# A change to a kernel

A Trainium2 kernel in Tile for eight cores. Each change is traced through the code before it is run; then its result is given, and at the end why.

## The inputs

From the reference program:

~~~python
kernel_name = 'mk_adaln_d1_jaxref_r8_5e7944'
~~~

The reference program's inputs, by name, type and shape, before any split over the cores:

~~~text
L0_attn_x: bfloat16 [16, 512, 128]
L0_attn_w_qkv: bfloat16 [3072, 128]
L0_attn_w_out: bfloat16 [128, 1024]
L0_ffn_Wqkv: bfloat16 [384, 128]
L0_ffn_bqkv: bfloat16 [384]
L0_ffn_Wo: bfloat16 [128, 128]
L0_ffn_bo: bfloat16 [128]
L0_ffn_g1: bfloat16 [128]
L0_ffn_be1: bfloat16 [128]
L0_ffn_g2: bfloat16 [128]
L0_ffn_be2: bfloat16 [128]
L0_ffn_Wg: bfloat16 [8, 128]
L0_ffn_W1: bfloat16 [8, 128, 512]
L0_ffn_b1: bfloat16 [8, 512]
L0_ffn_W2: bfloat16 [8, 512, 128]
L0_ffn_b2: bfloat16 [8, 128]
L0_c: bfloat16 [16, 128]
L0_wmod: bfloat16 [128, 768]
~~~

## The kernel

This version passes the check below. Parts that the changes do not touch are left out, as marked.

~~~python
from concourse import mybir
import concourse.bass as bass
import numpy as np
import ml_dtypes
from concourse.kernels.custom_comms.mesh import tile_mesh_allgather_device
BF = mybir.dt.bfloat16
F32 = mybir.dt.float32
A = mybir.AluOpType
F = mybir.ActivationFunctionType
NPBF = ml_dtypes.bfloat16
def input_shard_spec():
    return {}
def _pos(i):
    return (i % 8) * 4 + i // 8
def _tables():
    inv = 1.0 / 10000.0 ** (np.arange(0, 64, 2) / 64.0)
    rt = np.zeros((128, 96, 128), np.float32)
    for blk in range(3):
        for i in range(32):
            ang = (32 * blk + _pos(i)) * inv
            cs, sn = np.cos(ang), np.sin(ang)
            r = np.zeros((64, 64))
# ... lines 23 to 32 left out
        for tau in range(2):
# ... lines 34 to 50 left out
    ident = np.eye(128, dtype=np.float32)
    bm = (np.arange(128)[:, None] // 16 == np.arange(128)[None, :] // 16).astype(np.float32)
# ... lines 53 to 56 left out
    dm1 = np.tile((np.eye(8) - 1.0).reshape(1, 64), (128, 1)).astype(np.float32)
    bfc = np.concatenate([bm, sel.reshape(128, 128), dm1, m64, m32, sel4], axis=1).astype(NPBF)
    iota = np.tile(np.arange(8, dtype=np.float32), (128, 4))
    f32c = np.concatenate([ident, iota], axis=1).astype(np.float32)
    return rt.astype(NPBF), m.astype(NPBF), ident.astype(NPBF), bfc, selt.reshape(128, 2048).astype(NPBF), f32c
def kernel(tc, ins, outs):
# ... lines 63 to 73 left out
    BIAS = 0.8
    def pick(ca, cd):
        if load[0] + ca * BIAS <= load[1] + cd:
            load[0] += ca * BIAS
            return "a"
        load[1] += cd
        return "d"
    def evac(out, in_, n=512, eng=None):
        if (eng or pick(n / 1.2 + 55, n / 0.96 + 65)) == "a":
            return s.activation(out, in_, F.Copy)
        return v.tensor_copy(out, in_)
    def urgent(gen, off=400):
        while True:
            with tc.high_priority(offset=off):
                try:
                    next(gen)
                except StopIteration:
                    return
            yield
# ... lines 93 to 98 left out
    ):
        def bw(shape, dt=F32):
            return ba(shape, dt)
        def ba(shape, dt=F32):
            return ps.tile(shape, dt, name="ba", bufs=5)
        def bo(shape, dt=F32):
            return ba(shape, dt)
        def bm(shape, dt=F32):
            return ps.tile(shape, dt, name="bm", bufs=3)
        with tc.block(name="main", schedule_with_timeline_sim=True):
            x = ins["L0_attn_x"]
            wqkv = ins["L0_attn_w_qkv"]
            xs = cst.tile([128, 3, 512], BF, name="xs")
            def load_x(blk):
                t0 = (pid * 64 + 480) % 512 if blk == 0 else pid * 64 + 32 * (blk - 1)
                nc.sync.dma_start(out=xs[:, blk, :], in_=x[:, bass.ds(t0, 32), :].rearrange("b (th tl) c -> th b (tl c)", tl=4))
            rt = {}
            def load_rt(blk):
                rt[blk] = big.tile([128, 32, 128], BF, name=f"rt{blk}", tag="rt", bufs=3)
                nc.sync.dma_start(out=rt[blk][:], in_=d_rt[:, 32 * blk:32 * blk + 32, :])
            c_t = cst.tile([16, 128], BF, name="c_t")
            wkn = big.tile([128, 8, 128], BF, name="wkn", tag="PG", bufs=8)
            wqn = big.tile([128, 8, 128], BF, name="wqn", tag="PG", bufs=8)
            wvn = big.tile([128, 8, 128], BF, name="wvn", tag="PG", bufs=8)
            won = big.tile([128, 1024], BF, name="won", tag="PG", bufs=8)
            identt = cst.tile([128, 128], BF, name="identt")
            ident = identt[:]
            wmod = cst.tile([128, 768], BF, name="wmod")
            bfc = cst.tile([128, 580], BF, name="bfc")
# ... lines 128 to 143 left out
            eps5 = cst.tile([128, 1], F32, name="eps5")
            g.memset(eps5[:], 1e-5)
            eps6 = cst.tile([128, 1], F32, name="eps6")
            g.memset(eps6[:], 1e-6)
            ones4 = cst.tile([4, 128], BF, name="ones4")
            g.memset(ones4[:], 1.0)
            zer = cst.tile([1, 512], BF, name="zer")
            g.memset(zer[:], 0.0)
            ones1 = cst.tile([1, 128], BF, name="ones1")
            g.memset(ones1[:], 1.0)
            mask = cst.tile([128, 2, 32], BF, name="mask")
# ... lines 155 to 161 left out
            selt_t = cst.tile([128, 1024], BF, name="selt_t")
            nc.sync.dma_start(out=selt_t[:], in_=d_selt[:, 0:1024])
            sel8_t = cst.tile([8, 1024], BF, name="sel8_t")
# ... lines 165 to 167 left out
            f32c = cst.tile([128, 160], F32, name="f32c")
# ... lines 169 to 171 left out
            fqkv = cst.tile([128, 3, 128], BF, name="fqkv")
            nc.sync.dma_start(out=fqkv[:], in_=ins["L0_ffn_Wqkv"][:].rearrange("(j p) c -> p j c", p=128))
            fwo = cst.tile([128, 128], BF, name="fwo")
            nc.sync.dma_start(out=fwo[:], in_=ins["L0_ffn_Wo"][:, :])
            rows = cst.tile([1, 5, 128], BF, name="rows")
            for i, n in enumerate(("bo", "g1", "be1", "g2", "be2")):
                g.dma_start(out=rows[0:1, i, :], in_=ins["L0_ffn_" + n][:].unsqueeze(0))
            bq = cst.tile([3, 128], BF, name="bq")
            g.dma_start(out=bq[:], in_=ins["L0_ffn_bqkv"][:].rearrange("(j p) -> j p", p=128))
            wg = cst.tile([8, 128], BF, name="wg")
            g.dma_start(out=wg[:], in_=ins["L0_ffn_Wg"][:, :])
            b1t = cst.tile([8, 512], BF, name="b1t")
            g.dma_start(out=b1t[:], in_=ins["L0_ffn_b1"][:, :])
            b2t = cst.tile([8, 128], BF, name="b2t")
            g.dma_start(out=b2t[:], in_=ins["L0_ffn_b2"][:, :])
            with tc.high_priority():
                pt = bm([128, 16], BF)
                pe.transpose(pt[:], c_t[:], ident[0:16, 0:16])
                sg = cst.tile([128, 5, 16], F32, name="sg")
# ... lines 191 to 198 left out
                silT = cst.tile([128, 2, 8, 16], BF, name="silT")
                sgb = sg[:, 0].unsqueeze(1).to_broadcast([128, 8, 16])
                v.tensor_copy(silT[:, 0], sgb)
                v.tensor_tensor(silT[:, 1], sgb, silT[:, 0], op=A.subtract)
# ... lines 203 to 207 left out
                modb = cst.tile([128, 2, 128], BF, name="modb")
                v.tensor_scalar(modb[:, 1], pm[0][:, 1], 1.0, None, op0=A.add)
                v.tensor_copy(modb[:, 0], pm[0][:, 0])
            modf = cst.tile([128, 2, 128], F32, name="modf")
            modg = cst.tile([128, 2, 128], F32, name="modg")
            tmpg = cst.tile([128, 2, 128], F32, name="tmpg")
            def mods_rest():
                v.tensor_copy(modf[:, 0], pm[1][:, 0])
                v.tensor_scalar(modf[:, 1], pm[1][:, 1], 1.0, None, op0=A.add)
                for i in range(2):
                    v.tensor_scalar(tmpg[:, i], pm[i][:, 2], 0.0, 2.0, op0=A.is_ge, op1=A.mult)
                    v.tensor_copy(modg[:, i], pm[i][:, 2])
                v.scalar_tensor_tensor(modg[:], modg[:], -1.0, modg[:], op0=A.mult, op1=A.max)
                v.tensor_scalar(modg[:], modg[:], 0.25, None, op0=A.max)
                v.scalar_tensor_tensor(modg[:], tmpg[:], -1.0, modg[:], op0=A.add, op1=A.mult)
            def bcn(ap, n):
                return ap.unsqueeze(1).to_broadcast([128, n, 128])
            def ln_rstd(src, n):
                st = wk.tile([128, 4, 6], F32, name="st", bufs=4)
                mv = wk.tile([128, 4, 2], F32, name="mv", bufs=4)
                for k in range(n):
                    v.bn_stats(st[:, k], src[:, k])
                for k in range(n):
                    v.bn_aggr(mv[:, k], st[:, k])
                rs = wk.tile([128, 4], F32, name="rs", bufs=4)
                s.activation(rs[:, 0:n], mv[:, 0:n, 1], F.Ln, bias=eps5[:, 0:1])
                s.activation(rs[:, 0:n], rs[:, 0:n], F.Exp, scale=-0.5)
                return mv, rs
            hT = cst.tile([128, 16, 96], BF, name="hT")
            def prep(blk):
                xv = xs[:, blk, :].rearrange("p (k c) -> p k c", k=4)
                mv, rs = ln_rstd(xv, 4)
                h = wk.tile([128, 4, 128], BF, name="h")
                for k in range(4):
                    v.tensor_scalar(h[:, k], xv[:, k], mv[:, k, 0:1], rs[:, k:k + 1], op0=A.subtract, op1=A.mult)
                ve = v if blk == 1 else g
                ve.tensor_tensor(h[:], h[:], bcn(modb[:, 1], 4), op=A.mult)
                ve.tensor_tensor(h[:], h[:], bcn(modb[:, 0], 4), op=A.add)
                ss = wk.tile([128, 4], F32, name="ss")
                junk = wk.tile([128, 128], BF, name="junk", bufs=1)
                jnk2 = wk.tile([128, 128], BF, name="jnk2", bufs=1)
# ... lines 249 to 258 left out
                for k in range(4):
                    pe.transpose(p[:, k], h[:, k], ident)
                evac(hT[:, :, 32 * blk:32 * blk + 32], p[:].rearrange("p a (t b) -> p b (a t)", b=16))
            wqT = cst.tile([128, 1024], BF, name="wqT")
            wkT = cst.tile([128, 1024], BF, name="wkT")
            def wtrans(src, dst, eng):
                p = ba([128, 8, 128], BF)
                for j in range(8):
                    pe.transpose(p[:, j], src[:, j], ident)
                dv = dst[:].rearrange("c (p j) -> c j p", j=8)
                evac(dv, p[:], 1024, eng=eng)
            woT = big.tile([128, 8, 128], BF, name="woT", tag="PG", bufs=8)
            Mh = cst.tile([128, 2, 8, 128], BF, name="Mh")
            def prep_M():
                p = ba([128, 8, 128], BF)
                for j in range(8):
                    pe.transpose(p[:, j], won[:, j * 128:(j + 1) * 128], ident)
                evac(woT[:, 0:4], p[:, 0:4])
                evac(woT[:, 4:8], p[:, 4:8])
                yield
                for hf in range(2):
                    q = [ba([128, 4, 128]) for _ in range(2)]
                    for c in range(4):
                        for par in range(2):
                            pr = slice(par * 64, par * 64 + 64)
                            pe.matmul(q[par][:, c], wvn[pr, hf * 4 + c], woT[pr, hf * 4 + c], start=True, stop=True)
                    for par in range(2):
                        evac(Mh[:, par, hf * 4:hf * 4 + 4], q[par][:])
                    yield
            LIM = 80.0
            esc = cst.tile([128, 2], F32, name="esc")
            oks = cst.tile([128, 2], F32, name="oks")
            gsum = cst.tile([128, 20], F32, name="gsum")
            gsb = cst.tile([128, 20], BF, name="gsb")
            badi = cst.tile([1, 1], mybir.dt.int32, name="badi")
            def squares(p, n, col):
                for c in range(n):
                    jk = wk.tile([128, 128], BF, name="junk", bufs=1)
                    s.activation(jk[:], p[:, c], F.Square, accum_out=gsum[:, col + c:col + c + 1])
            def flag(ok, n, col, scale):
                okb = wk.tile([4, 1], BF, name="okb", bufs=1)
                v.tensor_copy(okb[0:n], ok)
                p = bm([128, 1])
                pe.matmul(p[:], ones4[0:n], okb[0:n], start=True, stop=True)
                v.tensor_scalar(esc[:, col:col + 1], p[:], float(n), scale, op0=A.is_equal, op1=A.mult)
                v.tensor_scalar(oks[:, col:col + 1], p[:], float(n), None, op0=A.is_equal)
            def guard_attn():
                fs = wk.tile([2, 16], F32, name="fs", bufs=1)
                for t, wT in enumerate((wkT, wqT)):
                    p = ba([128, 8, 64])
                    for h in range(16):
                        w = wT[:, h * 64:h * 64 + 64]
                        pe.matmul(p[(h % 2) * 64:(h % 2) * 64 + 64, h // 2], w, w, start=True, stop=True)
                    G = wk.tile([128, 8, 64], BF, name="p2", bufs=1)
                    s.activation(G[:], p[:], F.Copy)
                    p2 = [ba([128, 8, 64]) for _ in range(2)]
                    for h in range(16):
                        r = slice((h % 2) * 64, (h % 2) * 64 + 64)
                        pe.matmul(p2[h % 2][r, h // 2], G[r, h // 2], G[r, h // 2], start=True, stop=True)
                    sq = wk.tile([128, 512], BF, name="yTf", bufs=1)
                    for hh in range(2):
                        r = slice(hh * 64, hh * 64 + 64)
                        s.activation(sq[r], p2[hh][r].rearrange("p a b -> p (a b)"), F.Square)
                    p = bm([2, 8, 64])
                    pe.matmul(p[:], sel[:, 0, 0:2], sq[:], start=True, stop=True)
                    v.tensor_reduce(fs[:, t * 8:t * 8 + 8], p[:], mybir.AxisListType.X, A.add)
                    yield
                pr = wk.tile([2, 8], F32, name="pr", bufs=1)
                v.tensor_tensor(pr[:], fs[:, 0:8], fs[:, 8:16], op=A.mult)
                v.tensor_scalar(pr[:], pr[:], (LIM / 16.0) ** 8, None, op0=A.is_le)
                ok = wk.tile([2, 1], F32, name="oka", bufs=1)
                v.tensor_reduce(ok[:], pr[:], mybir.AxisListType.X, A.min)
                flag(ok[:], 2, 0, 0.125)
                yield
            def guard_ffn():
                p = bm([128, 2, 128])
                for j in range(2):
                    pe.matmul(p[:, j], fqT[:, j], fqT[:, j], start=True, stop=True)
                G = wk.tile([128, 4, 128], BF, name="p2", bufs=1)
                v.tensor_tensor(G[:, 0:2], p[:], bcn(m32, 2), op=A.mult)
                p = bm([128, 2, 128])
                for j in range(2):
                    pe.matmul(p[:, j], G[:, j], G[:, j], start=True, stop=True)
                v.tensor_copy(G[:, 2:4], p[:])
                yield
                p = bm([128, 2, 128])
                for j in range(2):
                    pe.matmul(p[:, j], G[:, 2 + j], G[:, 2 + j], start=True, stop=True)
                squares(p, 2, 16)
                v.tensor_tensor(gsum[:, 18:20], fbf[:], fbf[:], op=A.mult)
                v.tensor_copy(gsb[:, 16:20], gsum[:, 16:20])
                p = bm([4, 4])
                pe.matmul(p[:], sel4, gsb[:, 16:20], start=True, stop=True)
                lf = wk.tile([4, 4], F32, name="lf", bufs=1)
                s.activation(lf[:], p[:], F.Ln, bias=eps5[0:4, 0:1])
                s.activation(lf[:, 0:2], lf[:, 0:2], F.Exp, scale=1.0 / 16)
                s.activation(lf[:, 2:4], lf[:, 2:4], F.Exp, scale=0.5)
                yield
                mm = wk.tile([128, 2], F32, name="mm", bufs=1)
                v.tensor_reduce(mm[:], modf[:], mybir.AxisListType.X, A.max, apply_absolute_value=True)
                p = bm([2, 128])
                pe.transpose(p[:], mm[:], idf)
                m1 = wk.tile([2, 1], F32, name="m1", bufs=1)
                v.tensor_reduce(m1[:], p[:], mybir.AxisListType.X, A.max)
                m1b = wk.tile([2, 1], BF, name="m1b", bufs=1)
                v.tensor_scalar(m1b[:], m1[:], 1.005 * float(np.sqrt(128.0)), None, op0=A.mult)
                p = bm([4, 1])
                pe.matmul(p[:], ones4[0:2, 0:4], m1b[:], start=True, stop=True)
                nrm = wk.tile([4, 1], F32, name="nrm", bufs=1)
                v.tensor_copy(nrm[:], p[:])
                u = wk.tile([4, 3], F32, name="u", bufs=1)
                v.scalar_tensor_tensor(u[:, 0:2], lf[:, 0:2], nrm[:, 0:1], lf[:, 2:4], op0=A.mult, op1=A.add)
                v.tensor_tensor(u[:, 2:3], u[:, 0:1], u[:, 1:2], op=A.mult)
                v.tensor_scalar(u[:, 2:3], u[:, 2:3], LIM * float(np.sqrt(32.0)), None, op0=A.is_le)
                flag(u[:, 2:3], 4, 1, float(1.0 / np.sqrt(32.0)))
                v.tensor_tensor(oks[0:1, 0:1], oks[0:1, 0:1], oks[0:1, 1:2], op=A.mult)
                v.tensor_scalar(badi[:], oks[0:1, 0:1], -1.0, 1.0, op0=A.mult, op1=A.add)
                yield
            def exp_true_max(sc, dst, bias, halves, scale):
                n = 128 // halves
                for j in range(4):
                    cp = wk.tile([128, 128], F32, name="yTf", bufs=1)
                    v.tensor_copy(cp[:], sc[:, j * 128:(j + 1) * 128])
                    T = ba([128, 128])
                    pe.transpose(T[:], cp[:], idf)
                    ts = wk.tile([128, 128], F32, name="ts", bufs=1)
                    v.tensor_tensor(ts[:], T[:], bias, op=A.add)
                    mx = wk.tile([128, 2], F32, name="mm", bufs=1)
                    v.tensor_reduce(mx[:, 0:halves], ts[:].rearrange("p (h k) -> p h k", h=halves), mybir.AxisListType.X, A.max)
                    for hh in range(halves):
                        v.tensor_scalar(ts[:, hh * n:(hh + 1) * n], ts[:, hh * n:(hh + 1) * n], mx[:, hh:hh + 1], None, op0=A.subtract)
                    T = ba([128, 128])
                    pe.transpose(T[:], ts[:], idf)
                    s.activation(dst[:, j * 128:(j + 1) * 128], T[:], F.Exp, scale=scale)
            def mask_bias(src):
                p = bm([128, 128], BF)
                pe.transpose(p[:], src, ident)
                bias = wk.tile([128, 128], F32, name="bias", bufs=1)
                v.tensor_scalar(bias[:], p[:], -1.0, 30000.0, op0=A.add, op1=A.mult)
                return bias
            safe = False
            Kr = big.tile([128, 128, 96], BF, name="Kr", tag="Kr", bufs=1)
            Qr = big.tile([128, 128, 64], BF, name="Qr", tag="Qr", bufs=1)
            rr2 = [0]
            def bk(shape, wide):
                rr2[0] += 1
                return ((bw, ba, bw, ba, ba)[rr2[0] % 5] if wide else bw)(shape)
            raws = {}
            def proj(nm, blk, wide):
                wT = wkT if nm == "k" else wqT
                raw = raws[nm, blk] = big.tile([128, 32, 8, 16], BF, name="raw", tag="raw", bufs=2)
                for c in range(8):
                    p = bk([128, 512], wide)
                    pe.matmul(p[:], wT[:, c * 128:(c + 1) * 128], hT[:, :, 32 * blk:32 * blk + 32], start=True, stop=True)
                    evac(raw[:, :, c, :], p[:].rearrange("p (b i) -> p i b", b=16))
                    yield
            def rot(nm, blk, wide):
                dst, t0 = (Kr, 32 * blk) if nm == "k" else (Qr, 32 * (blk - 1))
                raw = raws[nm, blk]
                for i4 in range(8):
                    p = bk([128, 4, 128], wide)
                    for i in range(4):
                        pe.matmul(p[:, i], rt[blk][:, i4 * 4 + i, :], raw[:, i4 * 4 + i].rearrange("p c b -> p (c b)"), start=True, stop=True)
                    evac(dst[:, :, t0 + i4 * 4:t0 + i4 * 4 + 4], p[:].rearrange("p i n -> p n i"))
                    yield
            Zt = {}
            Rt = [cst.tile([128, 128], BF, name=f"R{i}") for i in range(4)]
            for t in Rt:
                g.memset(t[:], 0.0)
            def attention(tau):
                xk = wk.tile([128, 8, 128], BF, name="xk")
                p = ba([128, 8, 128], BF)
                for bp in range(8):
                    for b2 in range(2):
                        pe.transpose(p[b2 * 64:b2 * 64 + 64, bp], hT[:, 2 * bp + b2, 32 * tau:32 * tau + 64], ident)
                evac(xk[:, 0:4], p[:, 0:4])
                evac(xk[:, 4:8], p[:, 4:8])
                yield
                Zs = Zt[tau] = big.tile([128, 16, 512], BF, name="Zs", bufs=1)
                zv = Zs[:].rearrange("p h (i b) -> p h i b", b=16)
                mk = mask[:, tau, :].unsqueeze(1).to_broadcast([128, 16, 32])
                P, R = {}, {}
                if safe:
                    mk4 = wk.tile([128, 4, 32], BF, name="mk4", bufs=1)
                    v.tensor_copy(mk4[:], mask[:, tau, :].unsqueeze(1).to_broadcast([128, 4, 32]))
                    bias = mask_bias(mk4[:].rearrange("p a q -> p (a q)"))
                def scores(gq):
                    sc = [ba([128, 2, 256]) for _ in range(2)]
                    PG = big.tile([128, 2, 512], BF, name="PG", tag="PG", bufs=8)
                    for par in range(2):
                        P[gq, par] = PG[:, par].rearrange("p (b n) -> p b n", b=2)
                    for bpl in range(2):
                        for c in range(8):
                            for par in range(2):
                                for b2 in range(2):
                                    b = 4 * gq + 2 * bpl + b2
                                    pr = slice(par * 64, par * 64 + 64)
                                    pe.matmul(
                                        sc[par][b2 * 64:b2 * 64 + 64, bpl, c * 32:c * 32 + 32],
                                        Kr[pr, c * 16 + b, 32 * tau:32 * tau + 64],
                                        Qr[pr, c * 16 + b, 32 * tau:32 * tau + 32],
                                        start=True, stop=True,
                                    )
                        if bpl == 0:
                            yield
                    for par in range(2):
                        sv = sc[par][:].rearrange("p b n -> p (b n)")
                        if safe:
                            exp_true_max(sv, PG[:, par], bias[:], 2, 0.125)
                        else:
                            s.activation(PG[:, par], sv, F.Exp, scale=esc[:, 0:1])
                        load[0] += 480
                    for par in range(2):
                        pv = PG[:, par].rearrange("p (a q) -> p a q", q=32)
                        (v if par == 0 else g).tensor_tensor(pv, pv, mk, op=A.mult)
                    yield
                def sums(gq):
                    S = ba([16, 128])
                    gi = 0
                    for par in range(2):
                        for bpl in range(2):
                            for qq in range(2):
                                pe.matmul(S[:], sel[:, gi], P[gq, par][:, bpl, qq * 128:qq * 128 + 128], start=gi == 0, stop=gi == 7)
                                gi += 1
                    R[gq] = Rt[gq]
                    Rl = wk.tile([16, 128], F32, name="Rl")
                    s.activation(Rl[:], S[:], F.Ln)
                    s.activation(R[gq][0:16], Rl[:], F.Exp, scale=-1.0)
                    load[0] += 350
                    yield
                def norm(gq):
                    for par in range(2):
                        rb = ba([128, 512])
                        for j in range(4):
                            pe.matmul(rb[:, j * 128:j * 128 + 128], selt[:, par * 4 + j], R[gq][:], start=True, stop=True)
                        pv = P[gq, par].rearrange("p b n -> p (b n)")
                        v.tensor_tensor(pv, pv, rb[:], op=A.mult)
                        load[1] += 600
                        yield
                def mix(gq):
                    for bpl in range(2):
                        bp = 2 * gq + bpl
                        z = [ba([128, 2, 256]) for _ in range(2)]
                        for par in range(2):
                            for b2 in range(2):
                                pr = slice(b2 * 64, b2 * 64 + 64)
                                pe.matmul(z[b2][:, par], xk[pr, bp], P[gq, par][pr, bpl], start=True, stop=True)
                        for b2 in range(2):
                            evac(zv[:, :, :, 2 * bp + b2], z[b2][:].rearrange("p a (h i) -> p (a h) i", i=32),
                                 eng="ad"[b2] if gq == 3 else None)
                        yield
                for st in (scores(0), scores(1), sums(0), scores(2), norm(0), sums(1), mix(0), scores(3), norm(1), sums(2),
                           mix(1), norm(2), sums(3), mix(2), norm(3), mix(3)):
                    yield from st
            fqT = cst.tile([128, 3, 128], BF, name="fqT")
            fwoT = cst.tile([128, 128], BF, name="fwoT")
            wgT = cst.tile([128, 8], F32, name="wgT")
            b1T = cst.tile([128, 8, 4], F32, name="b1T")
            fbf = cst.tile([128, 2], F32, name="fbf")
            fbv = cst.tile([128, 1], BF, name="fbv")
            bias_o = cst.tile([1, 128], BF, name="bias_o")
            bcs = cst.tile([128, 4, 128], F32, name="bcs")
            b2s = cst.tile([8, 2, 128], BF, name="b2s")
            w1 = big.tile([128, 8, 512], BF, name="w1", tag="rt", bufs=3)
            w2 = big.tile([128, 8, 4, 128], BF, name="w2", tag="rt", bufs=3)
            def load_w():
                nc.sync.dma_start(out=w1[:], in_=ins["L0_ffn_W1"][:].rearrange("e c f -> c e f"))
                nc.sync.dma_start(out=w2[:], in_=ins["L0_ffn_W2"][:].rearrange("e (p k) c -> p e k c", k=4))
            def prep_ffn():
                load_w()
                p = bm([128, 4, 128], BF)
                for j in range(3):
                    pe.transpose(p[:, j], fqkv[:, j], ident)
                pe.transpose(p[:, 3], fwo[:], ident)
                v.tensor_copy(fqT[:], p[:, 0:3])
                v.tensor_copy(fwoT[:], p[:, 3])
                yield
                p = bm([128, 48], BF)
                for k in range(4):
                    pe.transpose(p[:, 8 * k:8 * k + 8], b1t[:, k:512:4], ident[0:8, 0:8])
                pe.transpose(p[:, 32:40], wg[:], ident[0:8, 0:8])
                pe.transpose(p[:, 40:43], bq[:], ident[0:3, 0:3])
                v.tensor_copy(b1T[:], p[:, 0:32].rearrange("p (k e) -> p e k", e=8))
                v.tensor_copy(wgT[:], p[:, 32:40])
                v.tensor_copy(fbf[:], p[:, 40:42])
                v.tensor_copy(fbv[:], p[:, 42:43])
                p = bm([1, 128])
                pe.matmul(p[:], fbv[:], fwoT[:], start=True, stop=False)
                pe.matmul(p[:], ones1[0:1, 0:1], rows[0:1, 0, :], start=False, stop=True)
                v.tensor_copy(bias_o[:], p[:])
                yield
                p = bm([128, 4, 128])
                pe.matmul(p[:].rearrange("p a b -> p (a b)"), ones1[:], rows[0:1, 1:5, :].rearrange("o a b -> o (a b)"), start=True, stop=True)
                v.tensor_copy(bcs[:, 0:2], p[:, 0:2])
                v.tensor_tensor(bcs[:, 2:4], p[:, 2:4], bcn(modg[:, 1], 2), op=A.mult)
                yield
            x2t, yt, x2g = {}, {}, {}
            def affine(out, src, mv, rs, gain, shift, n):
                for k in range(n):
                    v.scalar_tensor_tensor(out[:, k], src[:, k], mv[:, k, 0:1], gain, op0=A.subtract, op1=A.mult)
                    v.scalar_tensor_tensor(out[:, k], out[:, k], rs[:, k:k + 1], shift, op0=A.mult, op1=A.add)
            def ffn_attn(tau):
                Zs = Zt[tau]
                xv = xs[:, tau + 1, :].rearrange("p (k c) -> p k c", k=4)
                po = bm([128, 4, 128])
                for k in range(4):
                    for h in range(16):
                        pe.matmul(po[:, k], Zs[:, h, k * 128:(k + 1) * 128], Mh[:, h // 8, h % 8], start=h == 0, stop=h == 15)
                    yield
                x2 = x2t[tau] = wk.tile([128, 4, 128], F32, name="x2")
                y = yt[tau] = wk.tile([128, 4, 128], F32, name="y")
                v.tensor_tensor(x2[:], po[:], bcn(modg[:, 0], 4), op=A.mult)
                v.tensor_tensor(x2[:], x2[:], xv, op=A.add)
                mv, rs = ln_rstd(x2, 4)
                yield
                h2 = wk.tile([128, 4, 128], F32, name="h2", bufs=1)
                affine(h2, x2, mv, rs, modf[:, 1], modf[:, 0], 4)
                yield
                p = bm([128, 512])
                for k in range(4):
                    pe.transpose(p[:, k * 128:(k + 1) * 128], h2[:, k], idf)
                h2T = wk.tile([128, 512], BF, name="h2T", bufs=1)
                evac(h2T[:], p[:], 512, eng="a")
                yield
                qk = wk.tile([128, 2, 512], BF, name="qk", bufs=1)
                p = [bm([128, 512]) for _ in range(2)]
                for j in range(2):
                    pe.matmul(p[j][:], fqT[:, j], h2T[:], start=True, stop=True)
                s.activation(qk[:, 0], p[0][:], F.Identity, bias=fbf[:, 0:1])
                v.tensor_scalar(qk[:, 1], p[1][:], fbf[:, 1:2], None, op0=A.add)
                yield
                vv = wk.tile([128, 4, 4, 33], BF, name="vv", bufs=1)
                g.memset(vv[:, :, :, 32:33], 1.0)
                p = bm([128, 4, 128])
                for k in range(4):
                    pe.matmul(p[:, k], h2T[:, k * 128:(k + 1) * 128], fqT[:, 2], start=True, stop=True)
                evac(vv[:, :, :, 0:32].rearrange("p k h d -> p (k h) d"), p[:].rearrange("p k (h d) -> p (k h) d", d=32), 512)
                yield
                p2 = wk.tile([128, 4, 4, 128], BF, name="p2", bufs=1)
                if safe:
                    bias = mask_bias(bmask)
                for h in range(4):
                    sc = bm([128, 4, 128])
                    for k in range(4):
                        pr = slice(h * 32, h * 32 + 32)
                        pe.matmul(sc[:, k], qk[pr, 1, k * 128:(k + 1) * 128], qk[pr, 0, k * 128:(k + 1) * 128], start=True, stop=True,
                                  tile_position=(h * 32, 0))
                    if safe:
                        exp_true_max(sc[:].rearrange("p k q -> p (k q)"), p2[:, h].rearrange("p k q -> p (k q)"), bias[:], 1, float(1.0 / np.sqrt(32.0)))
                    else:
                        s.activation(p2[:, h], sc[:], F.Exp, scale=esc[:, 1:2])
                    v.tensor_tensor(p2[:, h], p2[:, h], bcn(bmask, 4), op=A.mult)
                    yield
                o = wk.tile([128, 4, 4, 32], BF, name="o", bufs=1)
                for hf in range(2):
                    rr = wk.tile([128, 8, 1], F32, name="rr")
                    p = bm([128, 8, 33])
                    for k in range(2):
                        for h in range(4):
                            pe.matmul(p[:, k * 4 + h], p2[:, h, hf * 2 + k], vv[:, hf * 2 + k, h], start=True, stop=True)
                    v.reciprocal(rr[:], p[:, :, 32:33])
                    v.tensor_tensor(o[:, hf * 2:hf * 2 + 2].rearrange("p k h d -> p (k h) d"), p[:, :, 0:32], rr[:].to_broadcast([128, 8, 32]), op=A.mult)
                    yield
                p = bm([128, 512], BF)
                for k in range(4):
                    pe.transpose(p[:, k * 128:(k + 1) * 128], o[:, k].rearrange("p h d -> p (h d)"), ident)
                oT = wk.tile([128, 512], BF, name="oT", bufs=1)
                evac(oT[:], p[:], 512, eng="a")
                yield
                p = bm([128, 4, 128])
                pe.matmul(p[:], ones1[:], bias_o[:].unsqueeze(1).to_broadcast([1, 4, 128]), start=True, stop=False)
                for k in range(4):
                    pe.matmul(p[:, k], oT[:, k * 128:(k + 1) * 128], fwoT[:], start=False, stop=k == 3)
                v.tensor_tensor(y[:], p[:], h2[:], op=A.add)
                mv, rs = ln_rstd(y, 4)
                yield
                affine(y, y, mv, rs, bcs[:, 0], bcs[:, 1], 4)
                g.tensor_tensor(x2[:], x2[:], bcn(bcs[:, 3], 4), op=A.add)
                yield
            ohTt, ohbc, yTt, acct = {}, {}, {}, {}
            def route(tau):
                y = yt[tau]
                p = bm([128, 512])
                for k in range(4):
                    pe.transpose(p[:, k * 128:(k + 1) * 128], y[:, k], idf)
                yTf = wk.tile([128, 512], F32, name="yTf", bufs=1)
                v.tensor_copy(yTf[:], p[:])
                yT = yTt[tau] = wk.tile([128, 512], BF, name="yT")
                s.activation(yT[:], p[:], F.Copy)
                yield
                lg = bm([128, 4, 8])
                for k in range(4):
                    pe.matmul(lg[:, k], yTf[:, k * 128:(k + 1) * 128], wgT[:], start=True, stop=True)
                mx = wk.tile([128, 4, 8], F32, name="mx")
                ix = wk.tile([128, 4, 8], mybir.dt.uint32, name="ix")
                for k in range(4):
                    v.max(mx[:, k], lg[:, k])
                for k in range(4):
                    v.max_index(ix[:, k], mx[:, k], lg[:, k])
                ohb = wk.tile([128, 4, 8], BF, name="ohb")
                v.tensor_tensor(ohb[:], iota, ix[:, :, 0:1].to_broadcast([128, 4, 8]), op=A.is_equal)
                yield
                p = bm([8, 512], BF)
                for k in range(4):
                    pe.transpose(p[:, k * 128:(k + 1) * 128], ohb[:, k], ident)
                ohT = wk.tile([8, 512], BF, name="ohT")
                v.tensor_copy(ohT[:], p[:])
                ohTt[tau] = ohT
                ohd = tc.dram_tile([8, 512], BF, name=f"ohd{tau}")
                ohbc[tau] = big.tile([128, 8, 512], BF, name=f"ohbc{tau}", tag="rt" if tau == 0 else "raw", bufs=3 if tau == 0 else 2)
                nc.sync.dma_start(out=ohd, in_=ohT[:])
                nc.sync.dma_start(out=ohbc[tau][:], in_=ohd.unsqueeze(0).to_broadcast([128, 8, 512]))
                yield
            def prep_moe():
                rb = cst.tile([128, 4, 8, 8], BF, name="rbm")
                for k in range(4):
                    v.scalar_tensor_tensor(rb[:, k], b1T[:, :, k].unsqueeze(2).to_broadcast([128, 8, 8]), 0.0,
                                           dm1, op0=A.max, op1=A.mult)
                p = bm([8, 128])
                for k in range(4):
                    for e in range(8):
                        pe.matmul(p[:], rb[:, k, e], w2[:, e, k], start=k + e == 0, stop=k + e == 10)
                b2f = cst.tile([8, 128], F32, name="b2f")
                v.tensor_tensor(b2f[:], p[:], b2t[:], op=A.add)
                v.tensor_copy(b2s[:, 0], b2f[:])
                v.tensor_tensor(b2s[:, 1], b2f[:], b2s[:, 0], op=A.subtract)
                yield
            def moe(tau):
                po = bo([128, 4, 128])
                pe.matmul(po[:].rearrange("p k c -> p (k c)"), zer[:, 0:128], zer[:], start=True, stop=False)
                for k in range(4):
                    for hl in range(2):
                        pe.matmul(po[:, k], ohTt[tau][:, k * 128:(k + 1) * 128], b2s[:, hl], start=False, stop=False)
                for e in range(8):
                    ym = wk.tile([128, 512], BF, name="ym", bufs=2)
                    if e < 3:
                        with tc.high_priority(offset=300):
                            p = bk([128, 512], False)
                            pe.matmul(p[:], sel8[:, e], ohTt[tau][:], start=True, stop=True)
                            v.tensor_tensor(ym[:], yTt[tau][:], p[:], op=A.mult)
                    else:
                        (v if e % 2 == 0 else g).tensor_tensor(ym[:], yTt[tau][:], ohbc[tau][:, e], op=A.mult)
                    hh = wk.tile([128, 4, 512], BF, name="hh", bufs=3)
                    for f in range(4):
                        p = bk([128, 512], tau == 1)
                        pe.matmul(p[:], w1[:, e, f:512:4], ym[:], start=True, stop=True)
                        bias = b1T[:, e, f:f + 1]
                        if pick(570, 660) == "a":
                            s.activation(hh[:, f], p[:], F.Relu, bias=bias)
                        else:
                            v.tensor_scalar(hh[:, f], p[:], bias, 0.0, op0=A.add, op1=A.max)
                        yield
                    for k in range(4):
                        for f in range(4):
                            pe.matmul(po[:, k], hh[:, f, k * 128:(k + 1) * 128], w2[:, e, f], start=False, stop=e == 7 and f == 3 and k == 3)
                    yield
                acc = acct[tau] = wk.tile([128, 4, 128], F32, name="acc")
                v.tensor_tensor(acc[:], po[:], yt[tau][:], op=A.add)
                yield
            def finish(tau):
                acc = acct[tau]
                mv, rs = ln_rstd(acc, 4)
                yield
                parts = 1 if tau == 0 else 2
                if tau == 0:
                    nm = wk.tile([128, 4], F32, name="nm", bufs=1)
                    v.scalar_tensor_tensor(nm[:], mv[:, :, 0], -1.0, rs[:], op0=A.mult, op1=A.mult)
                n = 4 // parts
                for hf in range(parts):
                    zo = cst.tile([128, n, 128], BF, name=f"zo{tau}{hf}")
                    for k in range(n):
                        kk = hf * n + k
                        if tau == 0:
                            s.activation(acc[:, kk], acc[:, kk], F.Identity, bias=nm[:, kk:kk + 1], scale=rs[:, kk:kk + 1])
                            continue
                        v.scalar_tensor_tensor(acc[:, kk], acc[:, kk], mv[:, kk, 0:1], bcs[:, 2], op0=A.subtract, op1=A.mult)
                        v.scalar_tensor_tensor(zo[:, k], acc[:, kk], rs[:, kk:kk + 1], x2t[tau][:, kk], op0=A.mult, op1=A.add)
                    if tau == 0:
                        g.tensor_tensor(acc[:], acc[:], bcn(bcs[:, 2], 4), op=A.mult)
                        g.tensor_tensor(zo[:], acc[:], x2t[tau][:], op=A.add)
                    tag = "Kr" if tau == 0 else ("Qr", "raw")[hf]
                    ev = big.tile([128, 8, n * 128], BF, name=f"ev{tau}{hf}", tag=tag, bufs=2 if tag == "raw" else 1)
                    tile_mesh_allgather_device(tc, ev[:], zo[:].rearrange("p k c -> p (k c)"), "R p f -> S p R f", replica_groups=[list(range(8))])
                    o = outs[0].rearrange("b (r t th tl) c -> t th b r tl c", t=2, tl=4, th=8)[tau]
                    nc.sync.dma_start(out=o[:, :, :, hf * n:(hf + 1) * n, :].rearrange("th b r tl c -> th b r (tl c)"), in_=ev[:])
                    yield
            def run(*gens):
                live = [[gen, w] for gen, w in gens]
                while live:
                    for it in list(live):
                        for _ in range(it[1]):
                            try:
                                next(it[0])
                            except StopIteration:
                                live.remove(it)
                                break
            def chain(*gens):
                for gen in gens:
                    yield from gen
            def both(a, b):
                live = [a, b]
                while live:
                    for it in list(live):
                        try:
                            next(it)
                            yield
                        except StopIteration:
                            live.remove(it)
            def alt(*gens):
                live = list(gens)
                while live:
                    for it in list(live):
                        try:
                            next(it)
                            yield
                        except StopIteration:
                            live.remove(it)
            def alt(*gens):
                live = list(gens)
                while live:
                    for it in list(live):
                        try:
                            next(it)
                            yield
                        except StopIteration:
                            live.remove(it)
            def go(*gens):
                for gen in gens:
                    for _ in gen:
                        pass
            def run_steps(gen, n):
                for _ in range(n):
                    next(gen)
            wtrans(wkn, wkT, "a")
            prep(1)
            wtrans(wqn, wqT, "a")
            go(guard_attn())
            k1 = proj("k", 1, True)
            run_steps(k1, 3)
            prep(0)
            mods_rest()
            go(k1)
            prep(2)
            go(alt(rot("k", 1, True), proj("q", 1, True)))
            go(alt(rot("q", 1, True), proj("k", 0, True)))
            run((alt(rot("k", 0, True), proj("k", 2, True)), 1), (prep_M(), 1))
            run((attention(0), 1), (chain(alt(rot("k", 2, False), proj("q", 2, False)), rot("q", 2, False), prep_ffn(), guard_ffn()), 1))
            run((urgent(chain(ffn_attn(0), route(0)), 1500), 1), (attention(1), 1))
            go(prep_moe())
            run((moe(0), 1), (urgent(chain(ffn_attn(1), route(1)), 1500), 1))
            run((moe(1), 2), (finish(0), 1))
            run((finish(1), 1))
        bad = nc.values_load(badi[0:1, 0:1], min_val=0, max_val=1)
        with tc.If(bad == 1):
            safe = True
            for blk in range(3):
                load_rt(blk)
            Kr = big.tile([128, 128, 96], BF, name="Kr", tag="Kr", bufs=1)
            Qr = big.tile([128, 128, 64], BF, name="Qr", tag="Qr", bufs=1)
            for nm, blk in (("k", 0), ("k", 1), ("k", 2), ("q", 1), ("q", 2)):
                go(proj(nm, blk, True), rot(nm, blk, True))
            w1 = big.tile([128, 8, 512], BF, name="w1", tag="rt", bufs=3)
            w2 = big.tile([128, 8, 4, 128], BF, name="w2", tag="rt", bufs=3)
            load_w()
            for tau in range(2):
                go(attention(tau), ffn_attn(tau), route(tau), moe(tau), finish(tau))
~~~

## The check

Each version is built for the chip and then run in the instruction-level simulator with its race detector on. The run must end, and the outputs must be finite and agree with the reference within bounds. A version can fail by a data race, a semaphore race, a deadlock, NaN or inf, wrong values, a read of memory that it has not written, or a refusal by the build. The simulator fills memory that was never written with NaN and refuses most reads of bytes that still belong to an earlier tile. Tile gives a tile its slot at its first write; tiles of one tag take their slots in the order in which the code first writes them, while other ready work may be reordered; a deadlock over slots is found when the kernel is built.

## Change 1, to the kernel above

~~~diff
--- before.py
+++ after.py
@@ -421,7 +421,11 @@
                         pe.matmul(p[:, i], rt[blk][:, i4 * 4 + i, :], raw[:, i4 * 4 + i].rearrange("p c b -> p (c b)"), start=True, stop=True)
                     evac(dst[:, :, t0 + i4 * 4:t0 + i4 * 4 + 4], p[:].rearrange("p i n -> p n i"))
                     yield
-            Zt = {}
+            aTt = {}
+            BIG = 65536.0
+            gaT = cst.tile([128, 16], F32, name="gaT")
+            nbm = cst.tile([128, 128], BF, name="nbm")
+            nmk = cst.tile([128, 32], BF, name="nmk")
             Rt = [cst.tile([128, 128], BF, name=f"R{i}") for i in range(4)]
             for t in Rt:
                 g.memset(t[:], 0.0)
@@ -434,8 +438,8 @@
                 evac(xk[:, 0:4], p[:, 0:4])
                 evac(xk[:, 4:8], p[:, 4:8])
                 yield
-                Zs = Zt[tau] = big.tile([128, 16, 512], BF, name="Zs", bufs=1)
-                zv = Zs[:].rearrange("p h (i b) -> p h i b", b=16)
+                aT = aTt[tau] = wk.tile([128, 32, 16], F32, name="aT")
+                Zg = {}
                 mk = mask[:, tau, :].unsqueeze(1).to_broadcast([128, 16, 32])
                 P, R = {}, {}
                 if safe:
@@ -496,6 +500,7 @@
                         load[1] += 600
                         yield
                 def mix(gq):
+                    Zg[gq] = big.tile([128, 16, 32, 4], BF, name="Zg", tag="Zg", bufs=3)
                     for bpl in range(2):
                         bp = 2 * gq + bpl
                         z = [ba([128, 2, 256]) for _ in range(2)]
@@ -504,11 +509,19 @@
                                 pr = slice(b2 * 64, b2 * 64 + 64)
                                 pe.matmul(z[b2][:, par], xk[pr, bp], P[gq, par][pr, bpl], start=True, stop=True)
                         for b2 in range(2):
-                            evac(zv[:, :, :, 2 * bp + b2], z[b2][:].rearrange("p a (h i) -> p (a h) i", i=32),
+                            evac(Zg[gq][:, :, :, 2 * bpl + b2], z[b2][:].rearrange("p a (h i) -> p (a h) i", i=32),
                                  eng="ad"[b2] if gq == 3 else None)
                         yield
-                for st in (scores(0), scores(1), sums(0), scores(2), norm(0), sums(1), mix(0), scores(3), norm(1), sums(2),
-                           mix(1), norm(2), sums(3), mix(2), norm(3), mix(3)):
+                def outp(gq):
+                    po = ba([128, 32, 4])
+                    for h in range(16):
+                        pe.matmul(po[:].rearrange("p i b -> p (i b)"), Mh[:, h // 8, h % 8], Zg[gq][:, h].rearrange("p i b -> p (i b)"), start=h == 0, stop=h == 15)
+                        if h == 7 and gq < 3:
+                            yield
+                    v.tensor_tensor(aT[:, :, 4 * gq:4 * gq + 4], po[:], gaT[:, 4 * gq:4 * gq + 4].unsqueeze(1).to_broadcast([128, 32, 4]), op=A.mult)
+                    yield
+                for st in (scores(0), scores(1), sums(0), scores(2), norm(0), sums(1), mix(0), scores(3), norm(1), urgent(outp(0)), sums(2),
+                           mix(1), norm(2), urgent(outp(1)), sums(3), mix(2), norm(3), urgent(outp(2)), mix(3), urgent(outp(3))):
                     yield from st
             fqT = cst.tile([128, 3, 128], BF, name="fqT")
             fwoT = cst.tile([128, 128], BF, name="fwoT")
@@ -526,6 +539,11 @@
                 nc.sync.dma_start(out=w2[:], in_=ins["L0_ffn_W2"][:].rearrange("e (p k) c -> p e k c", k=4))
             def prep_ffn():
                 load_w()
+                v.tensor_scalar(nbm[:], bmask, -1.0, BIG, op0=A.add, op1=A.mult)
+                v.tensor_scalar(nmk[:], mask[:, 1], -1.0, BIG, op0=A.add, op1=A.mult)
+                p = bm([128, 128])
+                pe.transpose(p[:], modg[:, 0], idf)
+                v.tensor_copy(gaT[:], p[:, 0:16])
                 p = bm([128, 4, 128], BF)
                 for j in range(3):
                     pe.transpose(p[:, j], fqkv[:, j], ident)
@@ -558,21 +576,17 @@
                     v.scalar_tensor_tensor(out[:, k], src[:, k], mv[:, k, 0:1], gain, op0=A.subtract, op1=A.mult)
                     v.scalar_tensor_tensor(out[:, k], out[:, k], rs[:, k:k + 1], shift, op0=A.mult, op1=A.add)
             def ffn_attn(tau):
-                Zs = Zt[tau]
-                xv = xs[:, tau + 1, :].rearrange("p (k c) -> p k c", k=4)
                 po = bm([128, 4, 128])
-                for k in range(4):
-                    for h in range(16):
-                        pe.matmul(po[:, k], Zs[:, h, k * 128:(k + 1) * 128], Mh[:, h // 8, h % 8], start=h == 0, stop=h == 15)
-                    yield
+                pe.matmul(po[:].rearrange("p k c -> p (k c)"), ident, xs[:, tau + 1, :], start=True, stop=False)
+                for k in range(4):
+                    pe.matmul(po[:, k], aTt[tau][:, 8 * k:8 * k + 8].rearrange("p i b -> p (i b)"), idf, start=False, stop=k == 3)
                 x2 = x2t[tau] = wk.tile([128, 4, 128], F32, name="x2")
                 y = yt[tau] = wk.tile([128, 4, 128], F32, name="y")
-                v.tensor_tensor(x2[:], po[:], bcn(modg[:, 0], 4), op=A.mult)
-                v.tensor_tensor(x2[:], x2[:], xv, op=A.add)
-                mv, rs = ln_rstd(x2, 4)
+                mv, rs = ln_rstd(po, 4)
                 yield
                 h2 = wk.tile([128, 4, 128], F32, name="h2", bufs=1)
-                affine(h2, x2, mv, rs, modf[:, 1], modf[:, 0], 4)
+                affine(h2, po, mv, rs, modf[:, 1], modf[:, 0], 4)
+                s.activation(x2[:], po[:], F.Copy)
                 yield
                 p = bm([128, 512])
                 for k in range(4):
@@ -599,15 +613,15 @@
                     bias = mask_bias(bmask)
                 for h in range(4):
                     sc = bm([128, 4, 128])
+                    pe.matmul(sc[:], ident, bcn(nbm[:], 4), start=True, stop=False)
                     for k in range(4):
                         pr = slice(h * 32, h * 32 + 32)
-                        pe.matmul(sc[:, k], qk[pr, 1, k * 128:(k + 1) * 128], qk[pr, 0, k * 128:(k + 1) * 128], start=True, stop=True,
+                        pe.matmul(sc[:, k], qk[pr, 1, k * 128:(k + 1) * 128], qk[pr, 0, k * 128:(k + 1) * 128], start=False, stop=k == 3,
                                   tile_position=(h * 32, 0))
                     if safe:
                         exp_true_max(sc[:].rearrange("p k q -> p (k q)"), p2[:, h].rearrange("p k q -> p (k q)"), bias[:], 1, float(1.0 / np.sqrt(32.0)))
                     else:
                         s.activation(p2[:, h], sc[:], F.Exp, scale=esc[:, 1:2])
-                    v.tensor_tensor(p2[:, h], p2[:, h], bcn(bmask, 4), op=A.mult)
                     yield
                 o = wk.tile([128, 4, 4, 32], BF, name="o", bufs=1)
                 for hf in range(2):
@@ -626,13 +640,13 @@
                 evac(oT[:], p[:], 512, eng="a")
                 yield
                 p = bm([128, 4, 128])
-                pe.matmul(p[:], ones1[:], bias_o[:].unsqueeze(1).to_broadcast([1, 4, 128]), start=True, stop=False)
+                pe.matmul(p[:].rearrange("p k c -> p (k c)"), idf, h2[:].rearrange("p k c -> p (k c)"), start=True, stop=False)
+                pe.matmul(p[:], ones1[:], bias_o[:].unsqueeze(1).to_broadcast([1, 4, 128]), start=False, stop=False)
                 for k in range(4):
                     pe.matmul(p[:, k], oT[:, k * 128:(k + 1) * 128], fwoT[:], start=False, stop=k == 3)
-                v.tensor_tensor(y[:], p[:], h2[:], op=A.add)
-                mv, rs = ln_rstd(y, 4)
-                yield
-                affine(y, y, mv, rs, bcs[:, 0], bcs[:, 1], 4)
+                mv, rs = ln_rstd(p, 4)
+                yield
+                affine(y, p, mv, rs, bcs[:, 0], bcs[:, 1], 4)
                 g.tensor_tensor(x2[:], x2[:], bcn(bcs[:, 3], 4), op=A.add)
                 yield
             ohTt, ohbc, yTt, acct = {}, {}, {}, {}
@@ -803,8 +817,7 @@
             go(alt(rot("q", 1, True), proj("k", 0, True)))
             run((alt(rot("k", 0, True), proj("k", 2, True)), 1), (prep_M(), 1))
             run((attention(0), 1), (chain(alt(rot("k", 2, False), proj("q", 2, False)), rot("q", 2, False), prep_ffn(), guard_ffn()), 1))
-            run((urgent(chain(ffn_attn(0), route(0)), 1500), 1), (attention(1), 1))
-            go(prep_moe())
+            run((urgent(chain(ffn_attn(0), route(0)), 1500), 1), (attention(1), 1), (prep_moe(), 1))
             run((moe(0), 1), (urgent(chain(ffn_attn(1), route(1)), 1500), 1))
             run((moe(1), 2), (finish(0), 1))
             run((finish(1), 1))
~~~

### Trace

1. Hunks, in diff order.
 - Setup: `Zt` goes; `aTt`, `BIG`, and the tiles `gaT` [128,16] F32, `nbm` [128,128] BF, `nmk` [128,32] BF arrive.
 - `attention`: `Zs` (16 KiB per partition) goes; `aT` [128,32,16] F32 and the dict `Zg` arrive.
 - `mix`: each `gq` takes `Zg[gq]`, tag "Zg", 3 slots of 4 KiB.
 - New `outp(gq)`: 16 matmuls into one `ba` bank, then a VectorE multiply by `gaT` into `aT`. The stage list gains four `urgent(outp(..))`.
 - `prep_ffn`: writes `nbm`, `nmk` and `gaT`, the last from a transpose of `modg[:, 0]`.
 - `ffn_attn`: residual and attention output accumulate in one bank `po`; statistics come from PSUM; the mask becomes a matmul of `nbm`; `h2` is added by an fp32 matmul.
 - `run` list: `prep_moe()` now runs beside `ffn_attn(0)`/`route(0)` and `attention(1)`.

2. Setup names. Who writes `gaT`? The only writer in the diff is `v.tensor_copy(gaT[:], p[:, 0:16])` in `prep_ffn`. The name is new, so lines left out of the earlier version cannot write it. No memset accompanies its creation (the memset loop covers only `Rt`). Its first reader is the multiply in `outp`, so their order has to be counted.

3. Count of `attention(0)`. `run((attention(0), 1), (chain(...), 1))` takes one step of each generator per round, attention first. The yields by stage are:
 - `xk`: step 1.
 - `scores(0)`: 2, 3. `scores(1)`: 4, 5.
 - `sums(0)`: 6. `scores(2)`: 7, 8.
 - `norm(0)`: 9, 10 (one yield per `par`).
 - `sums(1)`: 11. `mix(0)`: 12, 13.
 - `scores(3)`: 14, 15. `norm(1)`: 16, 17.
 - `urgent(outp(0))`: 18 stops at `if h == 7 and gq < 3`; 19 runs h = 8..15 and then `v.tensor_tensor(aT[:, :, 0:4], po[:], gaT[:, 0:4]...)`.
 
 `urgent` yields once per inner `next`, so it adds no step. The read of `gaT` is written in round 19.

4. Count of the chain.
 - `alt(rot("k", 2), proj("q", 2))` yields 8 + 8 = 16; the two exhausted generators are removed without a yield.
 - `rot("q", 2)` yields 8, giving calls 17 to 24.
 - `prep_ffn` is entered at call 25. Its first yield comes after the `fwoT` copy, so the `gaT` write falls in call 25, after attention's step 25 in that round.
 
 The read in round 19 is therefore written six rounds before the write. Both weights are 1, so nothing pulls the chain ahead.

5. Could scheduling reverse the two? Tile derives dependencies from the order in which code emits accesses. A read emitted before the write depends on no producer; the later write becomes a write after read. `tc.high_priority(offset=1500)` belongs to other generators, and the default 400 in `urgent` only raises `outp`'s urgency. No edge makes the round 19 multiply wait for call 25. Also, a tile obtains its slot at its first write, and at that read `gaT` has had none. This is a read of memory never written, on every schedule. The later steps: `sums(2)` 20, `mix(1)` 21–22, `norm(2)` 23–24, `outp(1)` 25–26, with its multiply at 26, after the write. Only `outp(0)` of tau 0 is early; tau 1 is fine.

6. `Zg` slots. `mix(3)` needs the fourth tile over 3 slots, so it waits for `Zg[0]`, last read by `outp(0)` at step 19, emitted before `mix(3)`. Across tau the same order holds. The slots close without a cycle.

7. Do `outp` matmuls fit one bank? `po` is [128, 32, 4] F32, 512 bytes per partition, one group with `start=h == 0`, `stop=h == 15`. It is held over one yield with five `ba` slots; its later half waits on no later `ba` tile. `Mh` is finished by `prep_M` in the previous `run`.

8. Token order in `po` of `ffn_attn`: `aT[:, 8k:8k+8]` gives 128 columns as (i, b). `_pos(i)` puts i = 8k + th at token 4·th + k, matching `xs`, whose partition is (th b) and whose chunk is tl = k. `gaT` takes columns 0:16, the sixteen b values at th = 0. That assumes `modg` repeats per th; the lines making `pm` are left out. The F32 stationary pairs with the F32 moving `idf`.

9. Accumulation flags in `po`, `sc` and `p`: each opens with one `start=True` matmul covering all 512 columns, then accumulates with `start=False`. The Trainium skill's PSUM page says a first matmul clears bits over the bank, and later ones add where bits are set. One group per bank, so nothing is cleared midway.

10. The `sc` mask: `nbm` holds 0 or -65536, exact in bf16. With scale 0.177 the exponent is about -11600, so `Exp` gives 0. Each head's `sc` has one row tile plus the full-array mask matmul, with no two disjoint row tiles in one bank. `nbm` is written at call 25, before `ffn_attn(0)`.

11. PSUM operands in `affine(h2, po, ...)`: one tensor input per instruction comes from PSUM, and `gain`/`shift` are in SBUF, within the one-PSUM-input limit. `x2` is now written by a ScalarE copy before its GpSimd add, which touches SBUF only.

12. `prep_moe` moved: it reads `b1T`, `w2`, `b2t`, all produced by `prep_ffn` or loads in the previous `run`. `b2s` is finished before `moe(0)`. Space shrinks by 16 KiB for `Zs` and grows by 12 KiB for `Zg` plus `aT` and the small tiles.

13. Weighing. Steps 3 to 5 give a certain fault: `outp(0)` multiplies by `gaT` in round 19, while its sole writer comes in round 25. NaN would follow if the read were let through, but the unwritten read comes first. Everything else traced closes. The forecast is a failure as a read of never-written memory.

Verdict before the run: it reads memory that it has not written, or goes out of bounds (chance of passing: 4 in 100).

### Result

The version read memory that it had not written, or went out of bounds.

~~~text
concourse.bass_interp.WorkerFailure: Worker process crashed during simulation: 1 (exit code 1), 2 (exit code 1), 3 (exit code 1), 4 (exit code 1), 5 (exit code 1), 6 (exit code 1), 7 (exit code 1), 8 (exit code 1)
Worker 1 raised RuntimeError: Attempt to read data for sbuf tensor gaT_218 (id: 52) accessed memory that's uninitialized
(The other workers' errors are in this exception's `raised`, and on stderr.)
~~~

## Trying a fix

Steps 2 to 5 found this fault: `gaT_218` is the `gaT` that `outp(0)` reads before `prep_ffn` writes it. A repair can emit the write ahead of `attention(0)`. The end of `mods_rest` suits, since `modg` becomes final there; adding a memset would give zeros.

~~~diff
--- before.py
+++ after.py
@@ -221,4 +221,7 @@
                 v.tensor_scalar(modg[:], modg[:], 0.25, None, op0=A.max)
                 v.scalar_tensor_tensor(modg[:], tmpg[:], -1.0, modg[:], op0=A.add, op1=A.mult)
+                p = bm([128, 128])
+                pe.transpose(p[:], modg[:, 0], idf)
+                v.tensor_copy(gaT[:], p[:, 0:16])
             def bcn(ap, n):
                 return ap.unsqueeze(1).to_broadcast([128, n, 128])
@@ -542,7 +545,4 @@
                 v.tensor_scalar(nbm[:], bmask, -1.0, BIG, op0=A.add, op1=A.mult)
                 v.tensor_scalar(nmk[:], mask[:, 1], -1.0, BIG, op0=A.add, op1=A.mult)
-                p = bm([128, 128])
-                pe.transpose(p[:], modg[:, 0], idf)
-                v.tensor_copy(gaT[:], p[:, 0:16])
                 p = bm([128, 4, 128], BF)
                 for j in range(3):
~~~

`mods_rest()` is called before `prep(2)`, so the write precedes every `outp`, and `gaT` is bound before that call. The `bm` tile moves, its one slot taken after the last reads of `pm`; SBUF use stays the same. The remaining risk is a fault the crash hid: the accumulation into `po`, the mask bias in `sc`, or wrong values from the token order. Those traced closed, which favours a pass. Chance of passing: 86 in 100.

The patched version passed the check.

The run confirms that the simulator accepts the write of `gaT` at the end of `mods_rest`; the patched version was not run on a chip. The patch cures the fault: `gaT` now holds the values of `modg` when `outp(0)` reads it. It gives up no part of the change, only the place of one transpose and copy in the code beside `attention(0)`. By the code's order the end of `prep_M` would serve as well.

## Why change 1 failed

The deciding rule comes from the language: Tile tracks hazards in the order the code writes accesses, so a copy emitted after the multiply becomes only a write after a read. Before the change, the product with `modg[:, 0]` stood in `ffn_attn`, in the `run` after `attention(0)`, and read `modg` directly, which `mods_rest()` had written.

The result on a chip would be harmed too: by the code's order the multiply would scale `aT[:, :, 0:4]` by leftover SBUF bytes. That is not run.

The trace in hindsight. The forecast before the first run was right, by the real cause. Steps 3 to 5 decided it, and a recount gives the same numbers. One detail of step 12 is false, without effect: `b2t` is loaded in the setup, not in the previous `run`, which is earlier still. Step 8 rests on the left-out lines making `pm` for its assumption that `modg` repeats per `th`; the patched version keeps the same `p[:, 0:16]`, which bears that out in the simulator. The slot, accumulation, mask and `prep_moe` lines of steps 6, 9, 10 and 12 are untouched by the patch, and pass in the simulator; that settles nothing about the chip.

To carry over. When a change adds a tile that one interleaved generator writes and another reads, count the `yield` calls of both up to the write and the read. Tile orders a read only after writes that the code emits earlier.
